# A change to a kernel

A Trainium2 kernel in raw Bass. Each change is traced through the code before it is run; then its result is given, and at the end why.

## The inputs

The reference program's inputs, by name, type and shape:

~~~text
x: float32 [2, 2048, 512]
ctx_1024: float32 [2, 77, 512]
L0_attn_W_in: float32 [1552, 512]
L0_attn_conv_w: float32 [1536, 4]
L0_attn_conv_b: float32 [1536]
L0_attn_A_param: float32 [16]
L0_attn_dt_bias: float32 [16]
L0_attn_W_out: float32 [512, 512]
L0_xattn_q_w: float32 [512, 512]
L0_xattn_q_b: float32 [512]
L0_xattn_k_w: float32 [512, 512]
L0_xattn_k_b: float32 [512]
L0_xattn_v_w: float32 [512, 512]
L0_xattn_v_b: float32 [512]
L0_xattn_o_w: float32 [512, 512]
L0_xattn_o_b: float32 [512]
L0_ffn_slot_query: float32 [1, 16, 512]
L0_ffn_d_Wq: float32 [512, 512]
L0_ffn_d_Wk: float32 [512, 512]
L0_ffn_d_Wv: float32 [512, 512]
L0_ffn_d_Wo: float32 [512, 512]
L0_ffn_d_bq: float32 [512]
L0_ffn_d_bk: float32 [512]
L0_ffn_d_bv: float32 [512]
L0_ffn_d_bo: float32 [512]
L0_ffn_c_Wq: float32 [512, 512]
L0_ffn_c_Wk: float32 [512, 512]
L0_ffn_c_Wv: float32 [512, 512]
L0_ffn_c_Wo: float32 [512, 512]
L0_ffn_c_bq: float32 [512]
L0_ffn_c_bk: float32 [512]
L0_ffn_c_bv: float32 [512]
L0_ffn_c_bo: float32 [512]
L0_ffn_e_ln_g: float32 [16, 512]
L0_ffn_e_ln_b: float32 [16, 512]
L0_ffn_e_W1: float32 [16, 512, 2048]
L0_ffn_e_b1: float32 [16, 2048]
L0_ffn_e_Wg: float32 [16, 512, 2048]
L0_ffn_e_bg: float32 [16, 2048]
L0_ffn_e_W2: float32 [16, 2048, 512]
L0_ffn_e_b2: float32 [16, 512]
~~~

## The kernel

This version passes the check below. Parts that the changes do not touch are left out, as marked.

~~~python
from contextlib import ExitStack
import concourse.bass as bass
import concourse.mybir as mybir
F32 = mybir.dt.float32
ALU = mybir.AluOpType
ACT = mybir.ActivationFunctionType
AX = mybir.AxisListType
P = 128
BATCH, SEQ, D = 2, 2048, 512
TOKENS = BATCH * SEQ
TILES = TOKENS // P
CHUNKS = SEQ // P
KC = D // P
HEADS = 16
HD = D // HEADS
HG = P // HD
GROUPS = HEADS // HG
# ... lines 18 to 21 left out
CTX = 77
SLOTS = 16
SROWS = HEADS * SLOTS
SM = SROWS // P
EXPERTS = 16
F = 2048
# ... lines 28 to 30 left out
KROWS = HG * CTX
PIECE = -(-KROWS // 3)
PIECES = [min(PIECE, KROWS - i * PIECE) for i in range(3)]
UNIT = 4096
UNITS = 6
FQ = F // 4
def broadcast(ap, shape):
    return ap.broadcast_to(shape)
# ... lines 39 to 48 left out
    def sb(self, name, shape):
        size = 1
        for n in shape[1:]:
            size *= n
        if self.arena is not None and self.used + size <= UNITS * UNIT:
            flat = self.arena[0:shape[0], self.used:self.used + size]
            self.used += size
            return shaped(flat, shape)
        return self.stack.enter_context(self.nc.sbuf_tensor(f"{self.tag}_{name}", shape, F32))
    def banks(self, n=8):
        return [self.stack.enter_context(self.nc.psum_tensor(f"{self.tag}_bank{i}", [P, 512], F32)) for i in range(n)]
    def sem(self, name):
        self.taken.append(self.nc.alloc_semaphore(f"{self.tag}_{name}"))
        return self.taken[-1]
    def sems(self, *names):
        return {n: self.sem(n) for n in names}
    def pair(self, name):
        return [self.sem(f"{name}{i}") for i in range(2)]
def shaped(flat, shape):
    names = "abcd"[:len(shape) - 1]
    dims = dict(zip(names, shape[1:]))
    return flat.rearrange(f"p ({' '.join(names)}) -> p {' '.join(names)}", **dims)
def wait_later(eng, sem, value):
    if not isinstance(value, int) or value > 0:
        eng.wait_ge(sem, value)
# ... lines 74 to 77 left out
        bias = st.sb("bias", [P, 1])
# ... lines 79 to 102 left out
        bk = st.sb("bk", [P, GROUPS])
# ... lines 104 to 107 left out
        bank = st.banks()
        s = st.sems("consts", "zeros", "small", "wdt_in", "ctx_in", "kw_in", "vw_in", "qw_in", "kT_in", "blk_used",
                    "dt_ready", "softplus", "dt_steps", "a_ready", "a_turned", "atok_ready", "cum_ready", "exp_ready",
                    "sums1", "sums2", "carry_steps", "norm_steps", "tables_ready", "k_ready", "v_ready", "vtok_ready",
                    "vbd_in", "q_ready", "sq_ready", "m1_ready", "kbias_ready", "kbd_done", "m1_done")
# ... lines 113 to 201 left out
                        last = nc.tensor.transpose(bank[6 + b][:, sub * P:(sub + 1) * P], arow[:, b, sub * P:(sub + 1) * P], hold["ident"][:])
# ... lines 203 to 276 left out
                        last = nc.vector.tensor_scalar(hold["kbd"][r, :, g, h, :],
                                                       bank[2 + g // 2][r, (g % 2) * 256:(g % 2) * 256 + BATCH * CTX].rearrange("p (b s) -> p b s", b=BATCH),
                                                       kb[r, g:g + 1], None, ALU.add)
# ... lines 280 to 300 left out
                    nc.vector.tensor_tensor(hold["rate"][:, b, :, :], pos[:, 0, :, :], rnorm[:, b, :, :], ALU.mult).then_inc(s["tables_ready"], 1)
# ... lines 302 to 313 left out
        last = nc.vector.bn_stats(stats[:, i, 0:6], x[i])
# ... lines 315 to 318 left out
        last = nc.vector.bn_aggr(stats[:, i, 6:8], stats[:, i, 0:6])
# ... lines 320 to 332 left out
        last = nc.vector.scalar_tensor_tensor(y, t, 1.5, y, ALU.add, ALU.mult)
        last.then_inc(sem, 1)
    dve.wait_ge(sem, first + LN_STEPS)
def layernorm(nc, dve, sem, first, x, stats, out):
    norm_factors(nc, dve, sem, first, x, stats)
    for i in range(len(x)):
        last = nc.vector.tensor_scalar(out[i], x[i], stats[:, i, 6:7], stats[:, i, 9:10], ALU.subtract, ALU.mult)
    return last
def mixer_weights(sp, io, hold, sem):
    for dst, src in ((hold["win"], io["WinT"][:, 0:CONV].rearrange("(k p) n -> p k n", p=P)), (hold["wout"], io["WoutT"].rearrange("(k p) n -> p k n", p=P)),
                     (hold["taps"], io["conv_w"]), (hold["convb"], io["conv_b"])):
        sp.dma_start(dst[:], src).then_inc(sem, 16)
MIXER_WEIGHTS = 4 * 16
def mixer_stage(nc, io, hold):
    with Stage(nc, "mix", hold["arena"]) as st:
# ... lines 348 to 358 left out
        rate = st.sb("rate", [P, BATCH, HEADS, HD])
# ... lines 360 to 362 left out
        stats = st.sb("stats", [P, BATCH, 12])
        x1 = [st.sb(f"x1_{i}", [P, BATCH, D]) for i in range(2)]
        bank = st.banks()
# ... lines 366 to 368 left out
        s = st.sems("zeros", "proj_done", "proj_out", "halo_done", "convC", "convB", "convX", "conv_tap", "conv_tapX",
                    "cbd_done", "b_turned", "btok_done", "x_turned", "xs_done", "scores_done", "scores_masked", "state_done",
                    "state_added", "y_done", "rate_done", "rate_turned", "rateT_done", "yT_done", "out_done", "res_done",
                    "ln_step", "x1_done")
# ... lines 373 to 376 left out
        def load_turned(sp, c, u):
            wait_later(sp, s["proj_done"], 3 * (c - 1))
            sp.dma_start(xT[u][:], io["xT"].rearrange("(k p) n -> p k n", p=P)[:, :, bass.ds(c * P, P)]).then_inc(xT_in[u], 16)
# ... lines 380 to 399 left out
                last = nc.tensor.transpose(BTURN[:, g * P:(g + 1) * P], conv[u][:, 4 + g, :], hold["ident"][:])
# ... lines 401 to 403 left out
                last = nc.tensor.transpose(XTURN[:, g * P:(g + 1) * P], conv[u][:, 8 + g, :], hold["ident"][:])
# ... lines 405 to 438 left out
                    last = nc.tensor.transpose(RATE[b][:, g * P:(g + 1) * P], rate[:, b, g * HG:(g + 1) * HG, :], hold["ident"][:])
# ... lines 440 to 553 left out
        with nc.Block() as block:
# ... lines 555 to 560 left out
                def step(c, u, half):
                    if ahead(c, 3):
                        load_turned(sp, c + 3, 1 - u)
                    if before(c, 2):
                        store(sp, c - 2, u)
                    if ahead(c, 1):
                        load_residual(sp, c + 1, 1 - u)
# ... lines 568 to 579 left out
                def step(c, u, half):
                    turn(pe, c, u)
                    score(pe, c, u, 0)
                    score(pe, c, u, 1)
                    add_to_state(pe, c)
                    score(pe, c, u, 2)
                    score(pe, c, u, 3)
                    weigh_steps(pe, c, u)
                    if ahead(c, 2):
                        project(pe, c + 2, u, half + 1, 0)
                    turn_rates(pe, c)
                    if ahead(c, 2):
                        project(pe, c + 2, u, half + 1, 1)
                        project(pe, c + 2, u, half + 1, 2)
                    project_out(pe, c)
                chunks(pe, step)
            @block.scalar
            def _(act):
# ... lines 598 to 606 left out
                def step(c, u, half):
                    take_b(act, c)
                    if ahead(c, 2):
                        take_projection(act, c + 2, u, 0)
                    take_rates(act, c)
                    if ahead(c, 2):
                        take_projection(act, c + 2, u, 1)
                        take_projection(act, c + 2, u, 2)
                    if ahead(c, 1):
                        spread_c(act, c + 1, 1 - u)
                    if ahead(c, 3):
                        pass_halo(act, c + 2, u)
                    if ahead(c, 1):
                        spread_rates(act, c + 1)
                chunks(act, step)
            @block.gpsimd
            def _(pool):
# ... lines 624 to 629 left out
                def step(c, u, half):
                    if ahead(c, 1):
                        convolve_x(pool, c + 1, 1 - u)
                chunks(pool, step)
            @block.vector
            def _(dve):
# ... lines 636 to 638 left out
                def step(c, u, half):
                    weigh_x(dve, c)
                    mask_scores(dve, c)
                    advance_state(dve, c)
                    if before(c, 1):
                        norm(dve, c - 1, 1 - u, half - 1 + u)
                    rate_outputs(dve, c)
                    if ahead(c, 1):
                        convolve(dve, c + 1, 1 - u)
# ... lines 648 to 662 stand in the diff
        wq = st.sb("wq", [P, KC, D])
# ... lines 664 to 678 left out
        stats = st.sb("stats", [P, 1, 12])
        x2 = [st.sb(f"x2_{i}", [P, D]) for i in range(2)]
        x2T = [st.sb(f"x2T{i}", [P, KC, P]) for i in range(2)]
# ... lines 682 to 689 left out
        bank = st.banks()
        SC, AV, TURN, OUT, SLOT, TOK = bank[0:3], bank[3], bank[4], bank[5], bank[6], bank[7]
# ... lines 692 to 698 left out
        HEADS_OF = [(i * SB, min((i + 1) * SB, HEADS)) for i in range(3)]
# ... lines 700 to 714 left out
                last = nc.tensor.transpose(TOK[:, k * P:(k + 1) * P], x1[u][:, k * P:(k + 1) * P], hold["ident"][:])
# ... lines 716 to 739 left out
                    last = nc.tensor.transpose(SC[i][0:w, g * P:(g + 1) * P], pr[:].rearrange("p h s -> p (h s)")[:, at:at + w], hold["ident"][:])
# ... lines 741 to 746 left out
                    last = nc.tensor.matmul(AV[:, g * P:(g + 1) * P], prT[0:w, i, g * P:(g + 1) * P], hold["vbd"][0:w, b, i, g, :],
                                            start=(i == 0), stop=(i == 2))
# ... lines 749 to 753 left out
                last = nc.tensor.transpose(TURN[:, k * P:(k + 1) * P], y[:, k * P:(k + 1) * P], hold["ident"][:])
# ... lines 755 to 765 left out
                last = nc.tensor.transpose(TURN[:, k * P:(k + 1) * P], x2[u][:, k * P:(k + 1) * P], hold["ident"][:])
# ... lines 767 to 779 left out
                last = nc.tensor.transpose(SLOT[:, SROWS + m * P:SROWS + (m + 1) * P], sp_pr[:, m, :], hold["ident"][:])
# ... lines 781 to 915 left out
        with nc.Block() as block:
            @block.sync
            def _(sp):
# ... lines 919 to 923 left out
                sp.dma_start(ob[:], broadcast(io["o_b"].rearrange("(o n) -> o n", o=1), [P, D])).then_inc(s["weights_in"], 16)
                def step(t, u, half, seq):
                    if ahead(t, 2):
                        load(sp, t + 2, u)
# ... lines 928 to 933 stand in the diff
                tiles(sp, step)
# ... lines 935 to 940 left out
            def _(pe):
# ... lines 942 to 947 left out
                def step(t, u, half, seq):
# ... lines 949 to 976 left out
            def _(act):
# ... lines 978 to 980 left out
                def step(t, u, half, seq):
                    take_probsT(act, t)
                    if before(t, 1):
                        take_x2T(act, t - 1, 1 - u, half - 1 + u)
                        slot_exponents(act, t - 1)
                    take_yT(act, t)
                    if before(t, 1):
                        take_slotsT(act, t - 1)
                    if ahead(t, 2):
                        take_x1T(act, t + 2)
                    if ahead(t, 1):
                        exponents(act, t + 1)
# ... lines 993 to 997 left out
            def _(dve):
# ... lines 999 to 1005 left out
                def step(t, u, half, seq):
# ... lines 1007 to 1029 left out
            def _(pool):
                pool.wait_ge(s["weights_in"], 4 * 16)
                add_bias(pool, 0, 0, 0)
                def step(t, u, half, seq):
                    if ahead(t, 1):
# ... lines 1035 to 1055 stand in the diff
        fold = st.sb("fold", [P, ROWS])
# ... lines 1057 to 1101 stand in the diff
            for i in range(4):
                last = nc.tensor.transpose(bank[2][:, i * P:(i + 1) * P], gu[:].rearrange("r (p i) -> r i p", i=4)[:, i, :], hold["ident"][:])
            last.then_inc(s["gu_turned"], 1)
            pe.wait_ge(s["guT_done"], e + 1)
# ... lines 1106 to 1119 stand in the diff
            nc.vector.tensor_tensor(pm[u][:], quarter[:], broadcast(pick[:, bass.ds(e, 1), :], [P, 4, ROWS]), ALU.mult).then_inc(s["hm_done"], 1)
        def combine_up(dve, e):
            dve.wait_ge(s["silu_done"], 2 * e + 2)
            wait_later(dve, s["gu_turned"], e)
            nc.vector.tensor_tensor(gu[:], up[:], gate[:], ALU.mult).then_inc(s["gu_done"], 1)
            dve.wait_ge(s["gu_turned"], e + 1)
            wait_later(dve, unit_used[5], e)
            nc.vector.tensor_copy(guT[:].rearrange("p i r -> p (i r)"), bank[2][:]).then_inc(s["guT_done"], 1)
        def activate(act, e):
            wait_later(act, s["gu_done"], e)
            for w, dst in ((0, up), (1, gate)):
                act.wait_ge(s["up_done"], 2 * e + w + 1)
# ... lines 1132 to 1174 stand in the diff
                nc.gpsimd.affine_select(out=p4, in_=p4, compare_op=ALU.not_equal, fill=1.0, base=0,
                                        pattern=[[1, EXPERTS], [0, BATCH], [-1, SLOTS]], channel_multiplier=0).then_inc(s["consts"], 1)
                for q in range(4):
# ... lines 1178 to 1192 stand in the diff
                    for m in range(SM):
                        i = b * SM + m
                        pe.wait_ge(s["zn_done"], i + 1)
# ... lines 1196 to 1202 stand in the diff
                        last = nc.tensor.matmul(bank[4][:, g * P:(g + 1) * P], dwv[:, k, g * P:(g + 1) * P],
                                                znT[:, k, :, g * HG * SLOTS:(g + 1) * HG * SLOTS], start=(k == 0), stop=(k == KC - 1))
                last.then_inc(s["ao_done"], 1)
                pe.wait_ge(s["aoT_done"], 1)
                for g in range(GROUPS):
                    last = nc.tensor.matmul(bank[5][0:ROWS, :], aoT[:, g, :, :], dwo[:, g, :], start=(g == 0), stop=(g == GROUPS - 1))
# ... lines 1209 to 1231 stand in the diff
                    for g in range(GROUPS):
# ... lines 1233 to 1246 stand in the diff
                            last = nc.tensor.matmul(out[j * half:(j + 1) * half, :], vbd[:, 2 * m + j, b, :, :], cwo[:, 2 * m + j, :], start=True, stop=True)
                        last.then_inc(s["vo_done"], 1)
            @block.scalar
            def _(act):
                for i in range(BATCH * SM):
# ... lines 1252 to 1261 stand in the diff
                                     ACT.Copy, scale=SCALE).then_inc(s["m2_out"], 1)
            @block.vector
            def _(dve):
                nc.vector.reciprocal(rsum[:], hold["sum"][:]).then_inc(s["rsum_done"], 1)
                dve.wait_ge(s["rsum_done"], 1)
# ... lines 1267 to 1330 stand in the diff
        den = st.sb("den", [P, T2 * HEADS])
        rden = [st.sb(f"rden{i}", [P, T2 * HEADS]) for i in range(2)]
        prT = [st.sb(f"prT{i}", [P, T2, SM, P]) for i in range(2)]
        xr = [st.sb(f"xr{i}", [P, T2, D]) for i in range(2)]
        stats = [st.sb(f"stats{i}", [P, T2, 12]) for i in range(2)]
        out = [st.sb(f"out{i}", [P, T2, D]) for i in range(2)]
# ... lines 1337 to 1353 stand in the diff
        def score(pe, i, u, half, b):
            pe.wait_ge(x2T_in[u], 16 * (half + 1))
# ... lines 1356 to 1362 stand in the diff
            pe.wait_ge(s["normed"], i + 1)
            wait_later(pe, s["prT_done"], i - 1)
            for j in range(T2):
                for m in range(SM):
                    at = (j * SM + m) * P
                    last = nc.tensor.transpose(bank[2 + u][:, at:at + P], pr[u][:, j, m * P:(m + 1) * P], hold["ident"][:])
# ... lines 1369 to 1374 left out
                    last = nc.tensor.matmul(bank[4 + 2 * u + j][:], prT[u][:, j, m, :], hold["vo"][:, b, m, :], start=(m == 0), stop=(m == SM - 1))
# ... lines 1376 to 1437 left out
        def ahead(i, n):
            return not isinstance(i, int) or i + n <= LAST
# ... lines 1440 to 1448 stand in the diff
                        load_turned(sp, i + 3, 1 - u)
                    if ahead(i, 1):
                        load_tokens(sp, i + 1, 1 - u)
                    if before(i, 1):
                        store(sp, i - 1, 1 - u)
# ... lines 1454 to 1458 left out
            def _(pe):
# ... lines 1460 to 1462 left out
                def step(i, u, half, seq):
                    if ahead(i, 2):
                        score(pe, i + 2, u, half + 1, seq(2))
                    project_out(pe, i, u, seq(0))
                    if ahead(i, 1):
                        turn(pe, i + 1, 1 - u)
                steps(pe, step)
            @block.scalar
            def _(act):
# ... lines 1472 to 1474 left out
                def step(i, u, half, seq):
                    if ahead(i, 2):
                        exponents(act, i + 2, u)
                    if ahead(i, 1):
                        take_turned(act, i + 1, 1 - u)
                    normalise(act, i, u, half)
                steps(act, step)
            @block.vector
            def _(dve):
# ... lines 1484 to 1486 left out
                def step(i, u, half, seq):
                    if ahead(i, 2):
                        take_scores(dve, i + 2, u, seq(2))
                    residual(dve, i, u, half)
                    if ahead(i, 2):
                        denominators(dve, i + 2, u)
                steps(dve, step)
            @block.gpsimd
            def _(pool):
# ... lines 1496 to 1498 left out
                def step(i, u, half, seq):
                    if ahead(i, 2):
                        softmax_shift(pool, i + 2, u)
                        softmax_norm(pool, i + 2, u)
                steps(pool, step)
def decoder_layer(nc, io):
    with Stage(nc, "all") as keep:
        ring = keep.sb("ring", [P, UNITS, UNIT])
        ring_in = [nc.alloc_semaphore(f"ring_in{i}") for i in range(UNITS)]
        hold = dict(
# ... lines 1509 to 1520 stand in the diff
            hold["kbd"] = att.sb("kbd", [P, BATCH, GROUPS, HG, CTX])
            hold["vbd"] = att.sb("vbd", [PIECE, BATCH, 3, GROUPS, P])
            hold["m1"] = att.sb("m1", [P, KC, SROWS])
            with Stage(nc, "mxw") as mxw:
                hold["win"] = mxw.sb("win", [P, KC, CONV])
# ... lines 1526 to 1539 stand in the diff
          "q_w": "L0_xattn_q_w", "q_b": "L0_xattn_q_b", "k_w": "L0_xattn_k_w", "k_b": "L0_xattn_k_b", "v_w": "L0_xattn_v_w",
          "v_b": "L0_xattn_v_b", "o_w": "L0_xattn_o_w", "o_b": "L0_xattn_o_b"}
# ... lines 1542 to 1544 left out
def kernel(**inputs):
# ... lines 1546 to 1555 left out
    slot = np.asarray(inputs["L0_ffn_slot_query"]).reshape(SLOTS, D)
# ... lines 1557 to 1564 left out
    io = {name: nc.dram_tensor(f"in_{name}", a.shape, F32, kind="ExternalInput").ap() for name, a in arrays.items()}
    io["out"] = nc.dram_tensor("out", [TOKENS, D], F32, kind="ExternalOutput").ap()
    io["x1"] = nc.dram_tensor("scratch_x1", [TOKENS, D], F32).ap()
    io["x2"] = nc.dram_tensor("scratch_x2", [TOKENS, D], F32).ap()
    io["x2T"] = nc.dram_tensor("scratch_x2T", [TOKENS, D], F32).ap()
# ... lines 1570 to 1572 left out
~~~

## The check

Each version is built for the chip and then run in the instruction-level simulator with its race detector on. The run must end, and the outputs must be finite and agree with the reference within bounds. A version can fail by a data race, a semaphore race, a deadlock, NaN or inf, wrong values, a read of memory that it has not written, or a refusal by the build. The simulator fills memory that was never written with NaN and refuses most reads of bytes that still belong to an earlier tile.

## Change 1, to the kernel above

~~~diff
--- before.py
+++ after.py
@@ -648,15 +648,15 @@
                 chunks(dve, step)
                 norm(dve, LAST, 1, CHUNKS // 2 - 1)
 def prefetch(sp, io, ring, ring_in, e, unit):
+    fetch_unit(sp, io, ring[:, unit, :], ring_in[unit], e, unit)
+def fetch_unit(sp, io, dst, arrived, e, unit):
     kind, half = unit // 2, unit % 2
     if kind < 2:
         src = (io["e_W1"], io["e_Wg"])[kind].rearrange("e (p k) f -> e p (k f)", p=P)[bass.ds(e, 1), :, half * UNIT:(half + 1) * UNIT]
-        dst = ring[:, unit, :]
-        sp.dma_start(dst, src.rearrange("o p f -> (o p) f")).then_inc(ring_in[unit], 16)
+        sp.dma_start(dst, src.rearrange("o p f -> (o p) f")).then_inc(arrived, 16)
     else:
         src = io["e_W2"].rearrange("e (q p s) n -> e p q (s n)", q=4, p=P)[bass.ds(e, 1), :, 2 * half:2 * half + 2, :]
-        dst = ring[:, unit, :].rearrange("p (q n) -> p q n", q=2)
-        sp.dma_start(dst, src.rearrange("o p q n -> (o p) q n")).then_inc(ring_in[unit], 16)
+        sp.dma_start(dst.rearrange("p (q n) -> p q n", q=2), src.rearrange("o p q n -> (o p) q n")).then_inc(arrived, 16)
 FIRST_UNITS = {1: (0, 1), CHUNKS - 2: (2, 3), CHUNKS: (4, 5)}
 def cross_stage(nc, io, hold, ring, ring_in):
     with Stage(nc, "crs") as st:
@@ -928,6 +928,9 @@
                     if before(t, 1):
                         store_x2(sp, t - 1, 1 - u)
                         store_x2T(sp, t - 1, 1 - u)
+                    if isinstance(t, int) and t == 2:
+                        for dst, src in ((hold["dwv"], io["d_Wv"]), (hold["dwo"], io["d_Wo"])):
+                            sp.dma_start(dst[:], src.rearrange("(k p) n -> p k n", p=P)).then_inc(hold["slot_w_in"], 16)
                     if isinstance(t, int) and t in FIRST_UNITS:
                         for unit in FIRST_UNITS[t]:
                             prefetch(sp, io, ring, ring_in, 0, unit)
@@ -1035,21 +1038,15 @@
                         add_bias(pool, t + 1, 1 - u, half + u)
                 tiles(pool, step)
 ROWS = BATCH * SLOTS
+EXTRA = 3
 def experts_stage(nc, io, hold, ring, ring_in):
     with Stage(nc, "exp") as st:
-        dwv = st.sb("dwv", [P, KC, D])
-        dwo = st.sb("dwo", [P, KC, D])
+        dwv, dwo = hold["dwv"], hold["dwo"]
         dbv = st.sb("dbv", [P, GROUPS])
-        dbo = st.sb("dbo", [ROWS, D])
-        slot = st.sb("slot", [ROWS, D])
-        ln_g = st.sb("ln_g", [ROWS, D])
-        ln_b = st.sb("ln_b", [ROWS, D])
-        b2 = st.sb("b2", [ROWS, D])
         rsum = st.sb("rsum", [P, BATCH, SM])
         znT = st.sb("znT", [P, KC, BATCH, SROWS])
         aoT = st.sb("aoT", [P, GROUPS, BATCH, SLOTS])
         o = st.sb("o", [ROWS, D])
-        h = st.sb("h", [ROWS, D])
         stats = st.sb("stats", [ROWS, 1, 12])
         hT = st.sb("hT", [P, KC, ROWS])
         pick = st.sb("pick", [P, EXPERTS, ROWS])
@@ -1057,45 +1054,66 @@
         hm = [st.sb(f"hm{i}", [P, KC, ROWS]) for i in range(2)]
         pm = [st.sb(f"pm{i}", [P, 4, ROWS]) for i in range(2)]
         quarter = st.sb("quarter", [P, 4, ROWS])
-        bias = st.sb("bias", [P, 2, FQ])
+        bias = [st.sb(f"bias{i}", [P, 2, FQ]) for i in range(2)]
         up = st.sb("up", [P, FQ])
         gate = st.sb("gate", [P, FQ])
         gu = st.sb("gu", [P, FQ])
         guT = st.sb("guT", [P, 4, P])
-        y4 = st.sb("y4", [P, D])
+        cbo = st.sb("cbo", [P, D])
+        cbqb = st.sb("cbqb", [P, GROUPS, P])
+        extra = [st.sb(f"extra{i}", [P, UNIT]) for i in range(EXTRA - 1)] + [hold["late"]]
+        slot, dbo, ln_g, b2 = up[0:ROWS, :], gate[0:ROWS, :], gu[0:ROWS, :], cbo[0:ROWS, :]
+        ln_b = guT[0:ROWS, :, :].rearrange("p i r -> p (i r)")
+        h = cbqb[0:ROWS, :, :].rearrange("p g r -> p (g r)")
         cwk, cwqT = dwv, dwo
         cwv = shaped(znT[:].rearrange("p k b r -> p (k b r)"), [P, KC, D])
         cwo = shaped(hold["z"][:].rearrange("p b m d -> p (b m d)"), [P, KC, D])
+        VO_BANKS = (4, 5, 7, 0)
         cbk = st.sb("cbk", [P, GROUPS])
         cbv = st.sb("cbv", [P, GROUPS])
         cbq = st.sb("cbq", [P, GROUPS])
-        cbo = st.sb("cbo", [P, D])
-        cbqb = st.sb("cbqb", [P, GROUPS, P])
-        oT = st.sb("oT", [P, KC, ROWS])
-        kbd = st.sb("kbd", [P, GROUPS, BATCH, HG, SLOTS])
-        vbd = st.sb("vbd", [P, GROUPS, BATCH, HG, SLOTS])
+        y4, k4, v4 = bias[0][:, 0, :], up, gate
+        oT = hT
+        kbd = shaped(gu[:], [P, GROUPS, BATCH, HG, SLOTS])
+        vbd = shaped(guT[:].rearrange("p i r -> p (i r)"), [P, GROUPS, BATCH, HG, SLOTS])
         bank = st.banks()
-        s = st.sems("slot_w_in", "rows_in", "comb_w_in", "zeros", "consts", "rsum_done", "zn_done", "zn_turned", "znT_done", "ao_done", "aoT_done",
-                    "wo_done", "o_step", "ln_step", "h_turned", "hT_done", "hm_done", "bias_in", "up_done", "silu_done", "gu_done",
-                    "gu_turned", "guT_done", "y4_done", "fold_done", "o_done", "o_turned", "oT_done",
-                    "k_done", "kbd_done", "v_done", "vbd_done", "qb_done", "m2_done", "m2_out", "kb_done", "vo_done", "vo_out")
+        slot_w_in = hold["slot_w_in"]
+        s = st.sems("dbv_in", "rows_in", "comb_w_in", "zeros", "consts", "rsum_done", "zn_done", "zn_turned", "znT_done", "ao_done", "aoT_done",
+                    "wo_done", "o_step", "ln_step", "h_turned", "hT_done", "hm_done", "up_done", "silu_done", "gu_done",
+                    "gu_turned", "guT_done", "y4_done", "o_turned", "oT_done",
+                    "k4_done", "k4_out", "v4_done", "v4_out", "k_done", "kbd_done", "v_done", "vbd_done", "qb_done", "m2_done", "m2_out", "kb_done", "vo_done", "vo_out")
         unit_used = [st.sem(f"unit_used{i}") for i in range(UNITS)]
-        def expert(pe, e, u):
+        bias_in = st.pair("bias_in")
+        extra_in = [st.sem(f"extra_in{i}") for i in range(EXTRA)]
+        def uses(unit, e):
+            skipped = unit < EXTRA and not (isinstance(e, int) and e < 2)
+            return e - 1 if skipped else e
+        def unit_of(pe, e, unit):
+            if isinstance(e, int) and e == 1 and unit < EXTRA:
+                pe.wait_ge(extra_in[unit], 16)
+                return extra[unit][:]
+            pe.wait_ge(ring_in[unit], 16 * (uses(unit, e) + 1))
+            return ring[:, unit, :]
+        def release(last, e, unit):
+            if not (isinstance(e, int) and e == 1 and unit < EXTRA):
+                last.then_inc(unit_used[unit], 1)
+        def expert(pe, e, u, half):
             pe.wait_ge(s["hm_done"], e + 1)
             wait_later(pe, s["silu_done"], 2 * e)
-            pe.wait_ge(s["bias_in"], 32 * (e + 1))
             for w in range(2):
                 for k in range(KC):
                     if k % 2 == 0:
-                        pe.wait_ge(ring_in[2 * w + k // 2], 16 * (e + 1))
+                        weights = unit_of(pe, e, 2 * w + k // 2)
                     for q in range(4):
                         at = (k % 2) * F + q * FQ
-                        last = nc.tensor.matmul(bank[w][q * ROWS:(q + 1) * ROWS, :], hm[u][:, k, :], ring[:, 2 * w + k // 2, at:at + FQ],
+                        last = nc.tensor.matmul(bank[w][q * ROWS:(q + 1) * ROWS, :], hm[u][:, k, :], weights[:, at:at + FQ],
                                                 start=(k == 0), stop=False)
                     if k % 2 == 1:
-                        last.then_inc(unit_used[2 * w + k // 2], 1)
+                        release(last, e, 2 * w + k // 2)
+                if w == 0:
+                    pe.wait_ge(bias_in[u], 32 * (half + 1))
                 for q in range(4):
-                    last = nc.tensor.matmul(bank[w][q * ROWS:(q + 1) * ROWS, :], pm[u][:, q, :], bias[:, w, :], start=False, stop=True)
+                    last = nc.tensor.matmul(bank[w][q * ROWS:(q + 1) * ROWS, :], pm[u][:, q, :], bias[u][:, w, :], start=False, stop=True)
                 last.then_inc(s["up_done"], 1)
             pe.wait_ge(s["gu_done"], e + 1)
             wait_later(pe, s["guT_done"], e)
@@ -1106,14 +1124,14 @@
             first = isinstance(e, int) and e == 0
             final = isinstance(e, int) and e == EXPERTS - 1
             for half in range(2):
-                pe.wait_ge(ring_in[4 + half], 16 * (e + 1))
+                weights = unit_of(pe, e, 4 + half)
                 for i in range(4):
                     for j in range(2):
                         q = 2 * half + j
                         last = nc.tensor.matmul(bank[3][q * ROWS:(q + 1) * ROWS, :], guT[:, i, q * ROWS:(q + 1) * ROWS],
-                                                ring[:, 4 + half, (j * 4 + i) * D:(j * 4 + i + 1) * D],
+                                                weights[:, (j * 4 + i) * D:(j * 4 + i + 1) * D],
                                                 start=first and i == 0, stop=final and i == 3, skip_group_check=True)
-                last.then_inc(unit_used[4 + half], 1)
+                release(last, e, 4 + half)
         def masked(dve, e, u):
             wait_later(dve, s["up_done"], 2 * e - 2)
             nc.vector.tensor_tensor(hm[u][:], hT[:], broadcast(pick[:, bass.ds(e, 1), :], [P, KC, ROWS]), ALU.mult)
@@ -1132,43 +1150,50 @@
                 nc.scalar.activation(dst[:], bank[w][:], ACT.Silu).then_inc(s["silu_done"], 1)
         def experts(eng, body):
             for e in (0, 1):
-                body(e, e)
+                body(e, e, 0)
             with eng.Fori(1, EXPERTS // 2 - 1) as i:
                 for u in (0, 1):
-                    body(2 * i + u, u)
+                    body(2 * i + u, u, i)
             for e in (EXPERTS - 2, EXPERTS - 1):
-                body(e, e % 2)
+                body(e, e % 2, e // 2)
         with nc.Block() as block:
             @block.sync
             def _(sp):
-                for dst, src in ((dwv, io["d_Wv"]), (dwo, io["d_Wo"])):
-                    sp.dma_start(dst[:], src.rearrange("(k p) n -> p k n", p=P)).then_inc(s["slot_w_in"], 16)
-                sp.dma_start(dbv[:], io["d_bv"]).then_inc(s["slot_w_in"], 16)
-                sp.dma_start(dbo[:], broadcast(io["d_bo"].rearrange("(o n) -> o n", o=1), [ROWS, D])).then_inc(s["rows_in"], 16)
+                sp.dma_start(dbv[:], io["d_bv"]).then_inc(s["dbv_in"], 16)
+                sp.dma_start(dbo, broadcast(io["d_bo"].rearrange("(o n) -> o n", o=1), [ROWS, D])).then_inc(s["rows_in"], 16)
                 for dst, src in ((slot, io["slot"]), (ln_g, io["e_ln_g"]), (ln_b, io["e_ln_b"]), (b2, io["e_b2"])):
                     for b in range(BATCH):
                         sp.dma_start(dst[b * SLOTS:(b + 1) * SLOTS, :], src).then_inc(s["rows_in"], 16)
-                def step(e, u):
+                for unit in range(EXTRA):
+                    fetch_unit(sp, io, extra[unit][:], extra_in[unit], 1, unit)
+                def step(e, u, half):
                     if isinstance(e, int) and e == 0:
                         return
                     for unit in range(UNITS):
-                        sp.wait_ge(unit_used[unit], e)
+                        if isinstance(e, int) and e == 1 and unit < EXTRA:
+                            continue
+                        sp.wait_ge(unit_used[unit], uses(unit, e))
                         prefetch(sp, io, ring, ring_in, e, unit)
                     if isinstance(e, int) and e == 1:
-                        sp.wait_ge(s["wo_done"], 1)
+                        sp.wait_ge(s["o_step"], 5)
                         for dst, src in ((cwk, io["c_Wk"]), (cwqT, io["c_WqT"]), (cwv, io["c_Wv"]), (cwo, io["c_Wo"])):
                             sp.dma_start(dst[:], src.rearrange("(k p) n -> p k n", p=P)).then_inc(s["comb_w_in"], 16)
                         for dst, src in ((cbk, io["c_bk"]), (cbv, io["c_bv"]), (cbq, io["c_bq"]),
                                          (cbo, broadcast(io["c_bo"].rearrange("(o n) -> o n", o=1), [P, D]))):
                             sp.dma_start(dst[:], src).then_inc(s["comb_w_in"], 16)
                 experts(sp, step)
+                sp.wait_ge(unit_used[0], EXPERTS - 1)
+                fetch_turned(sp, io, hold, 0, 0)
+                fetch_turned(sp, io, hold, 1, 1)
+                fetch_tokens(sp, io, hold, 0, 0)
             @block.gpsimd
             def _(pool):
                 nc.gpsimd.memset(pick[:], 0.0).then_inc(s["zeros"], 1)
                 nc.gpsimd.memset(fold[:], 0.0).then_inc(s["zeros"], 1)
-                nc.gpsimd.memset(bias[:], 0.0).then_inc(s["zeros"], 1)
+                for i in range(2):
+                    nc.gpsimd.memset(bias[i][:], 0.0).then_inc(s["zeros"], 1)
                 nc.gpsimd.memset(quarter[:], 0.0).then_inc(s["zeros"], 1)
-                pool.wait_ge(s["zeros"], 4)
+                pool.wait_ge(s["zeros"], 5)
                 nc.gpsimd.affine_select(out=quarter[:], in_=quarter[:], compare_op=ALU.not_equal, fill=1.0, base=0,
                                         pattern=[[-1, 4], [0, ROWS]], channel_multiplier=1).then_inc(s["consts"], 1)
                 p4 = pick[:].rearrange("p e (b r) -> p e b r", b=BATCH)
@@ -1178,15 +1203,17 @@
                     nc.gpsimd.affine_select(out=fold[:], in_=fold[:], compare_op=ALU.not_equal, fill=1.0, base=-q * ROWS,
                                             pattern=[[-1, ROWS]], channel_multiplier=1).then_inc(s["consts"], 1)
                     pool.wait_ge(s["consts"], q + 3)
+                def step(e, u, half):
+                    wait_later(pool, s["up_done"], 2 * e - 2)
+                    for w, src in ((0, io["e_b1"]), (1, io["e_bg"])):
+                        pool.dma_start(bias[u][0:4, w, :], src.rearrange("e (q f) -> e q f", q=4)[bass.ds(e, 1), :, :].rearrange("o q f -> (o q) f")).then_inc(bias_in[u], 16)
+                experts(pool, step)
+                pool.wait_ge(s["comb_w_in"], 8 * 16)
+                pool.wait_ge(s["hT_done"], 1)
+                nc.gpsimd.tensor_copy(cbqb[:], broadcast(cbq[:].unsqueeze(2), [P, GROUPS, P])).then_inc(s["qb_done"], 1)
+                pool.wait_ge(unit_used[5], EXPERTS)
                 nc.gpsimd.memset(kbd[:], 0.0).then_inc(s["zeros"], 1)
                 nc.gpsimd.memset(vbd[:], 0.0).then_inc(s["zeros"], 1)
-                def step(e, u):
-                    wait_later(pool, s["up_done"], 2 * e)
-                    for w, src in ((0, io["e_b1"]), (1, io["e_bg"])):
-                        pool.dma_start(bias[0:4, w, :], src.rearrange("e (q f) -> e q f", q=4)[bass.ds(e, 1), :, :].rearrange("o q f -> (o q) f")).then_inc(s["bias_in"], 16)
-                experts(pool, step)
-                pool.wait_ge(s["comb_w_in"], 8 * 16)
-                nc.gpsimd.tensor_copy(cbqb[:], broadcast(cbq[:].unsqueeze(2), [P, GROUPS, P])).then_inc(s["qb_done"], 1)
             @block.tensor
             def _(pe):
                 for b in range(BATCH):
@@ -1196,7 +1223,7 @@
                         for k in range(KC):
                             last = nc.tensor.transpose(bank[i][:, k * P:(k + 1) * P], hold["z"][:, b, m, k * P:(k + 1) * P], hold["ident"][:])
                         last.then_inc(s["zn_turned"], 1)
-                pe.wait_ge(s["slot_w_in"], 3 * 16)
+                pe.wait_ge(slot_w_in, 2 * 16)
                 pe.wait_ge(s["znT_done"], 4)
                 for g in range(GROUPS):
                     for k in range(KC):
@@ -1209,23 +1236,27 @@
                 last.then_inc(s["wo_done"], 1)
                 pe.wait_ge(s["o_step"], 4)
                 for k in range(KC):
-                    last = nc.tensor.transpose(bank[6][:, k * ROWS:(k + 1) * ROWS], h[:].rearrange("r (p k) -> r k p", k=KC)[:, k, :],
+                    last = nc.tensor.transpose(bank[6][:, k * ROWS:(k + 1) * ROWS], h.rearrange("r (p k) -> r k p", k=KC)[:, k, :],
                                                hold["ident"][0:ROWS, 0:ROWS])
                 last.then_inc(s["h_turned"], 1)
-                experts(pe, lambda e, u: expert(pe, e, u))
+                experts(pe, lambda e, u, half: expert(pe, e, u, half))
+                pe.wait_ge(s["o_step"], 5)
                 pe.wait_ge(s["y4_done"], 1)
-                nc.tensor.matmul(bank[4][0:ROWS, :], fold[:], y4[:], start=True, stop=True).then_inc(s["fold_done"], 1)
-                pe.wait_ge(s["o_done"], 1)
                 for k in range(KC):
-                    last = nc.tensor.transpose(bank[5][:, k * ROWS:(k + 1) * ROWS], o[:, k * P:(k + 1) * P], hold["ident"][0:ROWS, 0:ROWS])
+                    out = bank[5][:, k * ROWS:(k + 1) * ROWS]
+                    nc.tensor.matmul(out, o[:, k * P:(k + 1) * P], hold["ident"][0:ROWS, 0:ROWS], start=True, stop=False)
+                    last = nc.tensor.matmul(out, y4[:, k * P:(k + 1) * P], fold[:], start=False, stop=True)
                 last.then_inc(s["o_turned"], 1)
                 pe.wait_ge(s["comb_w_in"], 8 * 16)
                 pe.wait_ge(s["oT_done"], 1)
-                for w, bk, sem in ((cwk, bank[6], s["k_done"]), (cwv, bank[7], s["v_done"])):
+                for w, bk, sem in ((cwk, bank[6], s["k4_done"]), (cwv, bank[7], s["v4_done"])):
+                    for k in range(KC):
+                        last = nc.tensor.matmul(bk[k * ROWS:(k + 1) * ROWS, :], oT[:, k, :], w[:, k, :], start=True, stop=True)
+                    last.then_inc(sem, 1)
+                for src, bk, ready, sem in ((k4, bank[4], s["k4_out"], s["k_done"]), (v4, bank[5], s["v4_out"], s["v_done"])):
+                    pe.wait_ge(ready, 1)
                     for g in range(GROUPS):
-                        for k in range(KC):
-                            last = nc.tensor.matmul(bk[:, g * ROWS:(g + 1) * ROWS], w[:, k, g * P:(g + 1) * P], oT[:, k, :],
-                                                    start=(k == 0), stop=(k == KC - 1))
+                        last = nc.tensor.matmul(bk[:, g * ROWS:(g + 1) * ROWS], src[:, g * P:(g + 1) * P], fold[:], start=True, stop=True)
                     last.then_inc(sem, 1)
                 pe.wait_ge(s["kbd_done"], 1)
                 for k in range(KC):
@@ -1233,14 +1264,16 @@
                         last = nc.tensor.matmul(bank[k][:, g * P:(g + 1) * P], cwqT[:, g, k * P:(k + 1) * P], kbd[:, g, :, :, :], start=True, stop=True)
                     last.then_inc(s["m2_done"], 1)
                 pe.wait_ge(s["qb_done"], 1)
+                pe.wait_ge(s["k4_out"], 1)
                 for g in range(GROUPS):
                     last = nc.tensor.matmul(bank[6][:, g * P:(g + 1) * P], cbqb[:, g, :], kbd[:, g, :, :, :], start=True, stop=True)
                 last.then_inc(s["kb_done"], 1)
                 pe.wait_ge(s["vbd_done"], 1)
+                pe.wait_ge(s["v4_out"], 1)
                 half = HG * SLOTS
                 for b in range(BATCH):
                     for m in range(SM):
-                        out = bank[(4, 5, 7, 0)[b * SM + m]]
+                        out = bank[VO_BANKS[b * SM + m]]
                         if b * SM + m == 3:
                             pe.wait_ge(s["m2_out"], 1)
                         for j in range(2):
@@ -1252,10 +1285,12 @@
                     act.wait_ge(s["zn_turned"], i + 1)
                     nc.scalar.activation(znT[:, :, i // SM, (i % SM) * P:(i % SM + 1) * P], bank[i][:].rearrange("p (k r) -> p k r", k=KC),
                                          ACT.Copy).then_inc(s["znT_done"], 1)
-                experts(act, lambda e, u: activate(act, e))
+                experts(act, lambda e, u, half: activate(act, e))
+                act.wait_ge(s["k4_done"], 1)
+                nc.scalar.activation(k4[:], bank[6][:], ACT.Copy).then_inc(s["k4_out"], 1)
                 for k in range(KC):
                     act.wait_ge(s["m2_done"], k + 1)
-                    nc.scalar.activation(hold["m2"][:, :, k, :, :].rearrange("p b g r -> p g b r"),
+                    nc.scalar.activation(hold["m2"][:, :, k, :].rearrange("p b (g r) -> p g b r", g=GROUPS),
                                          bank[k][:].rearrange("p (g b r) -> p g b r", g=GROUPS, b=BATCH), ACT.Copy).then_inc(s["m2_out"], 1)
                 act.wait_ge(s["kb_done"], 1)
                 nc.scalar.activation(hold["kb2"][:].rearrange("p b g r -> p g b r"), bank[6][:].rearrange("p (g b r) -> p g b r", g=GROUPS, b=BATCH),
@@ -1267,64 +1302,67 @@
                 for b in range(BATCH):
                     for m in range(SM):
                         nc.vector.tensor_scalar(hold["z"][:, b, m, :], hold["z"][:, b, m, :], rsum[:, b, m:m + 1], None, ALU.mult).then_inc(s["zn_done"], 1)
-                dve.wait_ge(s["slot_w_in"], 3 * 16)
+                dve.wait_ge(s["rows_in"], 9 * 16)
+                nc.vector.tensor_tensor(slot, slot, dbo, ALU.add).then_inc(s["o_step"], 1)
+                dve.wait_ge(s["dbv_in"], 16)
                 dve.wait_ge(s["ao_done"], 1)
-                for g in range(GROUPS):
-                    for hh in range(HG):
-                        r = slice(hh * HD, (hh + 1) * HD)
-                        src = bank[4][r, g * P:(g + 1) * P].rearrange("p (b h q) -> p b h q", b=BATCH, h=HG)[:, :, hh, :]
-                        last = nc.vector.tensor_scalar(aoT[r, g, :, :], src, dbv[r, g:g + 1], None, ALU.add)
+                for hh in range(HG):
+                    r = slice(hh * HD, (hh + 1) * HD)
+                    src = bank[4][r, :].rearrange("p (gb h q) -> p gb h q", h=HG, q=SLOTS)[:, :, hh, :].rearrange("p (g b) q -> p g b q", g=GROUPS)
+                    last = nc.vector.tensor_tensor(aoT[r, :, :, :], src,
+                                                   broadcast(dbv[r, :].unsqueeze(2).unsqueeze(3), [HD, GROUPS, BATCH, SLOTS]), ALU.add)
                 last.then_inc(s["aoT_done"], 1)
-                dve.wait_ge(s["rows_in"], 9 * 16)
-                nc.vector.tensor_tensor(slot[:], slot[:], dbo[:], ALU.add).then_inc(s["o_step"], 1)
                 dve.wait_ge(s["o_step"], 1)
                 dve.wait_ge(s["wo_done"], 1)
-                nc.vector.tensor_tensor(o[:], bank[5][0:ROWS, :], slot[:], ALU.add).then_inc(s["o_step"], 1)
+                nc.vector.tensor_tensor(o[:], bank[5][0:ROWS, :], slot, ALU.add).then_inc(s["o_step"], 1)
                 dve.wait_ge(s["o_step"], 2)
-                layernorm(nc, dve, s["ln_step"], 0, [o[:]], stats, [h[:]]).then_inc(s["ln_step"], 1)
+                layernorm(nc, dve, s["ln_step"], 0, [o[:]], stats, [h]).then_inc(s["ln_step"], 1)
                 dve.wait_ge(s["ln_step"], LN_STEPS + 1)
-                nc.vector.tensor_tensor(h[:], h[:], ln_g[:], ALU.mult).then_inc(s["o_step"], 1)
+                nc.vector.tensor_tensor(h, h, ln_g, ALU.mult).then_inc(s["o_step"], 1)
                 dve.wait_ge(s["o_step"], 3)
-                nc.vector.tensor_tensor(h[:], h[:], ln_b[:], ALU.add).then_inc(s["o_step"], 1)
-                nc.vector.tensor_tensor(o[:], o[:], b2[:], ALU.add).then_inc(s["o_step"], 1)
+                nc.vector.tensor_tensor(h, h, ln_b, ALU.add).then_inc(s["o_step"], 1)
+                nc.vector.tensor_tensor(o[:], o[:], b2, ALU.add).then_inc(s["o_step"], 1)
                 dve.wait_ge(s["h_turned"], 1)
                 nc.vector.tensor_copy(hT[:].rearrange("p k r -> p (k r)"), bank[6][:, 0:KC * ROWS]).then_inc(s["hT_done"], 1)
                 dve.wait_ge(s["hT_done"], 1)
                 dve.wait_ge(s["consts"], 6)
                 masked(dve, 0, 0)
-                def step(e, u):
+                def step(e, u, half):
                     if not (isinstance(e, int) and e == EXPERTS - 1):
                         masked(dve, e + 1, 1 - u)
                     combine_up(dve, e)
                 experts(dve, step)
                 dve.wait_ge(unit_used[5], EXPERTS)
-                nc.vector.tensor_copy(y4[:], bank[3][:]).then_inc(s["y4_done"], 1)
-                dve.wait_ge(s["fold_done"], 1)
-                dve.wait_ge(s["o_step"], 5)
-                nc.vector.tensor_tensor(o[:], bank[4][0:ROWS, :], o[:], ALU.add).then_inc(s["o_done"], 1)
+                nc.vector.tensor_copy(y4, bank[3][:]).then_inc(s["y4_done"], 1)
                 dve.wait_ge(s["o_turned"], 1)
+                dve.wait_ge(s["hm_done"], EXPERTS)
                 nc.vector.tensor_copy(oT[:].rearrange("p k r -> p (k r)"), bank[5][:, 0:KC * ROWS]).then_inc(s["oT_done"], 1)
+                dve.wait_ge(s["v4_done"], 1)
+                nc.vector.tensor_copy(v4[:], bank[7][:]).then_inc(s["v4_out"], 1)
                 dve.wait_ge(s["comb_w_in"], 8 * 16)
-                dve.wait_ge(s["zeros"], 6)
-                for src, dst, bias_, ready, done in ((bank[6], kbd, cbk, s["k_done"], s["kbd_done"]), (bank[7], vbd, cbv, s["v_done"], s["vbd_done"])):
+                dve.wait_ge(s["zeros"], 7)
+                for src, dst, bias_, ready, done in ((bank[4], kbd, cbk, s["k_done"], s["kbd_done"]), (bank[5], vbd, cbv, s["v_done"], s["vbd_done"])):
                     dve.wait_ge(ready, 1)
-                    for g in range(GROUPS):
-                        for hh in range(HG):
-                            r = slice(hh * HD, (hh + 1) * HD)
-                            last = nc.vector.tensor_scalar(dst[r, g, :, hh, :], src[r, g * ROWS:(g + 1) * ROWS].rearrange("p (b q) -> p b q", b=BATCH),
-                                                           bias_[r, g:g + 1], None, ALU.add)
+                    for hh in range(HG):
+                        r = slice(hh * HD, (hh + 1) * HD)
+                        last = nc.vector.tensor_tensor(dst[r, :, :, hh, :], src[r, 0:GROUPS * ROWS].rearrange("p (g b q) -> p g b q", g=GROUPS, b=BATCH),
+                                                       broadcast(bias_[r, :].unsqueeze(2).unsqueeze(3), [HD, GROUPS, BATCH, SLOTS]), ALU.add)
                     last.then_inc(done, 1)
                 for i in range(BATCH * SM):
                     dve.wait_ge(s["vo_done"], i + 1)
-                    nc.vector.scalar_tensor_tensor(hold["vo"][:, i // SM, i % SM, :], cbo[:], 1.0 / HEADS, bank[(4, 5, 7, 0)[i]][:],
+                    nc.vector.scalar_tensor_tensor(hold["vo"][:, i // SM, i % SM, :], cbo[:], 1.0 / HEADS, bank[VO_BANKS[i]][:],
                                                    ALU.mult, ALU.add).then_inc(s["vo_out"], 1)
+T2 = 2
+def fetch_turned(sp, io, hold, i, u):
+    sp.dma_start(hold["x2T"][u][:].rearrange("p t k n -> p t (k n)"),
+                 io["x2T"].rearrange("(t p) n -> p t n", p=P)[:, bass.ds(i * T2, T2), :]).then_inc(hold["x2T_in"][u], 16)
+def fetch_tokens(sp, io, hold, i, u):
+    sp.dma_start(hold["x2"][u][:], io["x2"].rearrange("(t p) n -> p t n", p=P)[:, bass.ds(i * T2, T2), :]).then_inc(hold["x2_in"][u], 16)
 def combine_stage(nc, io, hold):
     with Stage(nc, "cmb") as st:
-        T2 = 2
         STEPS = TILES // T2
         PER_SEQ = STEPS // BATCH
-        x2T = [st.sb(f"x2T{i}", [P, T2, KC, P]) for i in range(2)]
-        x2 = [st.sb(f"x2_{i}", [P, T2, D]) for i in range(2)]
+        x2T, x2, x2T_in, x2_in = hold["x2T"], hold["x2"], hold["x2T_in"], hold["x2_in"]
         sc = [st.sb(f"sc{i}", [P, T2, SROWS]) for i in range(2)]
         pr = [st.sb(f"pr{i}", [P, T2, SROWS]) for i in range(2)]
         top = [st.sb(f"top{i}", [P, T2 * HEADS]) for i in range(2)]
@@ -1337,17 +1375,15 @@
         bank = st.banks()
         s = st.sems("sc_done", "sc_out", "top_done", "shifted", "exp_done", "den_done", "rden_done", "normed", "pr_turned", "prT_done",
                     "o_done", "res_done", "ln_step", "stats_done", "out_done")
-        x2T_in, x2_in, stored = st.pair("x2T_in"), st.pair("x2_in"), st.pair("stored")
+        stored = st.pair("stored")
         LAST = STEPS - 1
-        x2T_v = io["x2T"].rearrange("(t p) n -> p t n", p=P)
-        x2_v = io["x2"].rearrange("(t p) n -> p t n", p=P)
         out_v = io["out"].rearrange("(t p) n -> p t n", p=P)
         def load_turned(sp, i, u):
             wait_later(sp, s["sc_done"], i - 1)
-            sp.dma_start(x2T[u][:].rearrange("p t k n -> p t (k n)"), x2T_v[:, bass.ds(i * T2, T2), :]).then_inc(x2T_in[u], 16)
+            fetch_turned(sp, io, hold, i, u)
         def load_tokens(sp, i, u):
             wait_later(sp, s["res_done"], i - 1)
-            sp.dma_start(x2[u][:], x2_v[:, bass.ds(i * T2, T2), :]).then_inc(x2_in[u], 16)
+            fetch_tokens(sp, io, hold, i, u)
         def store(sp, i, u):
             sp.wait_ge(s["out_done"], i + 1)
             sp.dma_start(out_v[:, bass.ds(i * T2, T2), :], out[u][:]).then_inc(stored[u], 16)
@@ -1356,7 +1392,7 @@
             wait_later(pe, s["sc_out"], i - 1)
             for j in range(T2):
                 for k in range(KC):
-                    last = nc.tensor.matmul(bank[u][:, j * SROWS:(j + 1) * SROWS], x2T[u][:, j, k, :], hold["m2"][:, b, k, :, :],
+                    last = nc.tensor.matmul(bank[u][:, j * SROWS:(j + 1) * SROWS], x2T[u][:, j, k, :], hold["m2"][:, b, k, :],
                                             start=(k == 0), stop=(k == KC - 1))
             last.then_inc(s["sc_done"], 1)
         def turn(pe, i, u):
@@ -1440,9 +1476,6 @@
         with nc.Block() as block:
             @block.sync
             def _(sp):
-                load_turned(sp, 0, 0)
-                load_turned(sp, 1, 1)
-                load_tokens(sp, 0, 0)
                 load_turned(sp, 2, 0)
                 def step(i, u, half, seq):
                     if ahead(i, 3):
@@ -1509,12 +1542,13 @@
             arena=ring[:].rearrange("p u n -> p (u n)"),
             ident=keep.sb("ident", [P, P]),
             tri=keep.sb("tri", [P, P]),
-            decay=keep.sb("decay", [P, CHUNKS, HEADS]),
-            rate=keep.sb("rate", [P, BATCH, CHUNKS, HEADS]),
             kbias=keep.sb("kbias", [P, SM]),
             top=keep.sb("top", [P, BATCH, SM]),
             sum=keep.sb("sum", [P, BATCH, SM]),
             z=keep.sb("z", [P, BATCH, SM, D]),
+            dwv=keep.sb("dwv", [P, KC, D]),
+            dwo=keep.sb("dwo", [P, KC, D]),
+            slot_w_in=nc.alloc_semaphore("slot_w_in"),
         )
         with Stage(nc, "att") as att:
             hold["mask"] = att.sb("mask", [P, CTX])
@@ -1526,14 +1560,24 @@
                 hold["wout"] = mxw.sb("wout", [P, KC, D])
                 hold["taps"] = mxw.sb("taps", [P, CT, TAPS])
                 hold["convb"] = mxw.sb("convb", [P, CT])
+                hold["decay"] = mxw.sb("decay", [P, CHUNKS, HEADS])
+                hold["rate"] = mxw.sb("rate", [P, BATCH, CHUNKS, HEADS])
                 hold["mixer_in"] = mxw.sem("mixer_in")
                 tables_stage(nc, io, hold)
                 mixer_stage(nc, io, hold)
             cross_stage(nc, io, hold, ring, ring_in)
         with Stage(nc, "slt") as slt:
-            hold["m2"] = slt.sb("m2", [P, BATCH, KC, GROUPS, HG * SLOTS])
+            late = slt.sb("late", [P, UNIT])
+            n = BATCH * KC * SROWS
+            hold["late"] = late
+            hold["m2"] = shaped(late[:, 0:n], [P, BATCH, KC, SROWS])
+            hold["vo"] = shaped(late[:, n:n + BATCH * SM * D], [P, BATCH, SM, D])
             hold["kb2"] = slt.sb("kb2", [P, BATCH, GROUPS, HG * SLOTS])
-            hold["vo"] = slt.sb("vo", [P, BATCH, SM, D])
+            free = ring[:, 0, :]
+            n = T2 * D
+            hold["x2T"] = [shaped(free[:, i * n:(i + 1) * n], [P, T2, KC, P]) for i in range(2)]
+            hold["x2"] = [shaped(free[:, (2 + i) * n:(3 + i) * n], [P, T2, D]) for i in range(2)]
+            hold["x2T_in"], hold["x2_in"] = slt.pair("x2T_in"), slt.pair("x2_in")
             experts_stage(nc, io, hold, ring, ring_in)
             combine_stage(nc, io, hold)
 INPUTS = {"conv_w": "L0_attn_conv_w", "conv_b": "L0_attn_conv_b", "A_param": "L0_attn_A_param", "dt_bias": "L0_attn_dt_bias",
~~~

### Trace

1. Hunks in order.
- `fetch_unit` split out of `prefetch`; destination and semaphore become arguments.
- Cross stage: at `t == 2`, DMA of `dwv`, `dwo`, each +16 on `slot_w_in`.
- Experts buffers: `slot/dbo/ln_g/ln_b/b2/h` alias `up/gate/gu/guT/cbo/cbqb`; `y4` = `bias[0][:, 0, :]`; `k4/v4` = `up/gate`; `oT` = `hT`; `kbd/vbd` = `gu/guT`; `bias` doubled; three `extra` units.
- `uses`, `unit_of`, `release`: expert 1 takes units 0 to 2 from `extra`.
- SP, Pool, PE, ACT and DVE tails: new waits, K/V in four partition blocks folded, wider DVE ops.
- Combine: `x2T`, `x2` move to `ring[:, 0, :]`, fetched early. `m2`, `vo` move to `late`; `decay`, `rate` to `mxw`; `dwv`, `dwo` to `keep`.

2. Do the ring counts hold? Units 0 to 2 are loaded for e = 0, 2, ..., 15. At e=0 `uses` is 0 and PE waits 16. At e=2 SP waits `unit_used` 1 (released by e=0 alone) and PE waits 16*(1+1)=32, the second load. At e=8 the values are 7 and 128; at e=15, 14 and 240. Releases total 15, which is what `sp.wait_ge(unit_used[0], EXPERTS - 1)` asks. Units 3 to 5 keep e and 16*(e+1). Expert 1 waits `extra_in[unit]` 16, and `release` skips it. Closed.

3. Can a bias DMA overwrite a bias still in use? Pool waits `2 * e - 2` on `up_done`: for e=2 that is 2, both products of expert 0; for e=15 it is 28, experts 0 to 13. Each writes `bias[u]`, last read by e-2. PE waits `32 * (half + 1)`: 32 for e=0,1, 64 for e=2,3, 256 for e=14,15. Both DMAs of one expert are needed for each 32, and the next pair on that semaphore is issued only after PE's use. The memsets precede through `zeros` 5: pick, fold, two biases, quarter. Closed.

4. Are the row constants overwritten too soon? `rows_in` is 9*16: one `dbo` and four sources times two batches. `slot` and `dbo` are read under `o_step` 1 and 2, both waited by DVE; `ln_g` under `o_step` 3. ACT writes `up` only after `up_done` 1, which needs `hm_done` 1, placed after these. `ln_b` is read by the op behind `o_step` 4; `guT` is written by DVE itself after `gu_turned`, and PE reaches that turn only past its `o_step` 4 wait. `b2` is `cbo`: SP reloads it after `sp.wait_ge(s["o_step"], 5)`, which also covers `wo_done`, hence the reload of `dwv`, `dwo`, `znT` and `z`. `h` is `cbqb`: Pool writes it after `hT_done`, which follows PE's `h_turned`. Closed.

5. Tail aliases. `y4` is written after `unit_used[5]` 16, past every bias read. Pool clears `kbd` and `vbd` after the same count, so PE has read `gu` and `guT` for e=15. `oT` replaces `hT` after `hm_done` 16. ACT writes `k4` into `up` after `k4_done`, which lies beyond DVE's last `gu_done`. DVE writes `v4` into `gate`, which only DVE reads. `zeros` ends at 5+2=7. Closed.

6. Is the new arithmetic the same? `oT` chunk k in `bank[5]` is `o` chunk transposed by identity (K=32, start) plus `y4` chunk times `fold` (K=128, stop): the old fold, add and turn. Groups run one after another, so a later start clears bits of finished groups but not their data, as the Trainium skill's PSUM page states. K: four M=32 outputs at partitions 0, 32, 64, 96 hold products per k; `fold` then sums the blocks into [128, 32] per g, which equals the old sum over k. No M exceeds 128 and no N exceeds 512.

7. PSUM banks in the tail. `bank[4]` was last read for `aoT`; `bank[5]` for `oT`, and PE waits `oT_done`. ACT reads `bank[6]`, and PE's later `kb` product waits `k4_out`. `bank[7]` is reused for `vo` after `v4_out`; `bank[4]` and `bank[5]` after `kbd_done` and `vbd_done`; `bank[0]` after `m2_out` 1. `y4_done` covers `bank[3]` before `m2`. No unordered bank pair appears. The wait graph has no cycle: k4, v4, k, v, kbd, m2, vbd, vo.

8. Are the wider DVE ops legal? `aoT[r, :, :, :]` is [32, 4, 2, 16]. Its source columns g*128+b*64+h*16+q give steps 128, 64, 1, matching the old slice. The broadcast bias has steps 1, 0, 0. Each operand has three free dims, and the Trainium skill gives the two-tensor form three 3-D patterns, with partitions apart. One input is PSUM, one SBUF, both on quadrant hh. `dst[r, :, :, hh, :]` has steps 128, 64, 1. Legal.

9. `late`: `m2` takes 2*4*256=2048 elements and `vo` 2*2*512=2048, together 4096 = `UNIT`. Expert 1 reads it as `extra[2]` long before ACT's first `m2` write. Ring unit 0: `x2T` 2*1024 plus `x2` 2*1024 = 4096. SP writes there after `unit_used[0]` 15, its last read. Combine's first wait is 16 on `x2T_in[0]`, and `load_turned(2, 0)` waits `sc_done` 1. The pairs `x2T_in` and `x2_in` belong to `slt`, which outlives the two stages. Closed.

10. Does the experts stage fit? `keep`: ring 98304, ident and tri 1024, three small 40, `z`, `dwv`, `dwo` 24576: 123944. `slt`: 16384+2048=18432. `exp`: `znT` 8192, `aoT` 512, `o` 2048, `hT` 512, `pick` 2048, `fold` 128, `hm` and `pm` 2048, `quarter` 512, `bias` 8192, up to guT 8192, `cbo` and `cbqb` 4096, two extras 32768, small 128: 69376. The total is 211752 against about 212,800 bytes, leaving about 1,000 bytes; rounding of the small tensors would take a few hundred at most. It fits narrowly. Mixer and cross totals cannot be formed from the printed lines.

11. Who writes `dwv` before PE's `pe.wait_ge(slot_w_in, 2 * 16)`? Only the cross branch `isinstance(t, int) and t == 2`. Two DMAs give 32. If `tiles` runs t=2 inside a hardware loop, t is not an int, the branch is never emitted and PE would wait for ever. The body of `tiles` is left out; `FIRST_UNITS` shows integer trips at 1, 14 and 16 but says nothing of 2. This remains an open risk, not a finding. The buffers themselves are in `keep`, outside the arena, so a load there has no other user.

12. The printed lines show no fault. The riskiest new accesses are the early `x2T` loads into ring unit 0, closed by `sp.wait_ge(unit_used[0], EXPERTS - 1)`. The remaining exposure is a hang if t=2 is not unrolled, then the margin of about 1,000 bytes. A pass is forecast.

Verdict before the run: it passes the check (chance of passing: 69 in 100).

### Result

The version passed the check.

## Why change 1 passed

A near version failed with a semaphore race:

~~~text
SemaphoreRace: PE (I-7660) waits for semaphore $128 exp_bias_in >= 32, which can be met by Pool (I-7541) (incremented it to 16), Pool (I-7542) (incremented it to 32) and also by Pool (I-7543) (incremented it to 48), Pool (I-7544) (incremented it to 64): on hardware the wait may pass after either.
~~~

From that version to this one (the hunks that bear on the fault; 5 others are left out):

~~~diff
--- before.py
+++ after.py
@@ -1080,8 +1080,9 @@
         slot_w_in = hold["slot_w_in"]
         s = st.sems("dbv_in", "rows_in", "comb_w_in", "zeros", "consts", "rsum_done", "zn_done", "zn_turned", "znT_done", "ao_done", "aoT_done",
-                    "wo_done", "o_step", "ln_step", "h_turned", "hT_done", "hm_done", "bias_in", "up_done", "silu_done", "gu_done",
+                    "wo_done", "o_step", "ln_step", "h_turned", "hT_done", "hm_done", "up_done", "silu_done", "gu_done",
                     "gu_turned", "guT_done", "y4_done", "o_turned", "oT_done",
                     "k4_done", "k4_out", "v4_done", "v4_out", "k_done", "kbd_done", "v_done", "vbd_done", "qb_done", "m2_done", "m2_out", "kb_done", "vo_done", "vo_out")
         unit_used = [st.sem(f"unit_used{i}") for i in range(UNITS)]
+        bias_in = st.pair("bias_in")
         extra_in = [st.sem(f"extra_in{i}") for i in range(EXTRA)]
         def uses(unit, e):
@@ -1111,5 +1112,5 @@
                         release(last, e, 2 * w + k // 2)
                 if w == 0:
-                    pe.wait_ge(s["bias_in"], 32 * (e + 1))
+                    pe.wait_ge(bias_in[u], 32 * (half + 1))
                 for q in range(4):
                     last = nc.tensor.matmul(bank[w][q * ROWS:(q + 1) * ROWS, :], pm[u][:, q, :], bias[u][:, w, :], start=False, stop=True)
@@ -1150,10 +1151,10 @@
         def experts(eng, body):
             for e in (0, 1):
-                body(e, e)
+                body(e, e, 0)
             with eng.Fori(1, EXPERTS // 2 - 1) as i:
                 for u in (0, 1):
-                    body(2 * i + u, u)
+                    body(2 * i + u, u, i)
             for e in (EXPERTS - 2, EXPERTS - 1):
-                body(e, e % 2)
+                body(e, e % 2, e // 2)
         with nc.Block() as block:
             @block.sync
@@ -1203,8 +1204,8 @@
                                             pattern=[[-1, ROWS]], channel_multiplier=1).then_inc(s["consts"], 1)
                     pool.wait_ge(s["consts"], q + 3)
-                def step(e, u):
+                def step(e, u, half):
                     wait_later(pool, s["up_done"], 2 * e - 2)
                     for w, src in ((0, io["e_b1"]), (1, io["e_bg"])):
-                        pool.dma_start(bias[u][0:4, w, :], src.rearrange("e (q f) -> e q f", q=4)[bass.ds(e, 1), :, :].rearrange("o q f -> (o q) f")).then_inc(s["bias_in"], 16)
+                        pool.dma_start(bias[u][0:4, w, :], src.rearrange("e (q f) -> e q f", q=4)[bass.ds(e, 1), :, :].rearrange("o q f -> (o q) f")).then_inc(bias_in[u], 16)
                 experts(pool, step)
                 pool.wait_ge(s["comb_w_in"], 8 * 16)
~~~

The likeliest place to break is the expert bias load. The change lets Pool run one expert ahead into two buffers: `wait_later(pool, s["up_done"], 2 * e - 2)` gets -2 for e = 0 and 0 for e = 1 and emits no wait for either, so four bias DMAs can be in flight before any product is done. What keeps it right is `bias_in = st.pair("bias_in")`, with Pool's `.then_inc(bias_in[u], 16)` and PE's `pe.wait_ge(bias_in[u], 32 * (half + 1))`.

The near version has one `bias_in`. Its message names PE waiting for 32 while four Pool increments, to 16, 32, 48 and 64, can meet it; they are likely the two DMAs of expert 0 and the two of expert 1. The reason comes from the message, and the Trainium skill's DMA page agrees: DMAs finish independently, so with two experts' DMAs in flight on one semaphore the count for one can be filled by the other's; the page advises one semaphore per in-flight slot.

With the pair, e = 0 and e = 1 count on different semaphores. For e = 2 Pool waits for `up_done` 2, and PE raises that only past its wait for `bias_in[0]` at 32. So each semaphore carries one expert's two DMAs at a time, and only both complete the 32. The same wait orders the overwrite of `bias[u]` after the products of e - 2. A run of the pair on a chip: not run.

The trace in hindsight. The forecast was right. Step 3 decided it: the recount gives thresholds 32, 64 and 256 for `half` 0, 1 and 7, and Pool waits of 2 and 28 for e = 2 and e = 15. The last step named ring unit 0 as riskiest; the near run points to the bias semaphore that step 3 closed.

Step 5 is false in "`gate`, which only DVE reads": PE also reads it as `v4` in the fold products, after `pe.wait_ge(ready, 1)` on `v4_out`.

Step 10 rested on the printed allocations alone (211752 bytes of about 212,800), with the mixer and cross totals unformed; the build settles that all stages fit. Step 11 rested on the left-out body of `tiles`; the pass settles that the t = 2 loads are issued.

To carry over. When a DMA stream is double-buffered so that its issuer runs one trip ahead, check that each buffer has its own completion semaphore, or that each load on a shared one is ordered after the increments that the earlier wait counts or after that wait, and that the issuer's wait keeps the next load of that buffer behind the consumer's wait on it.
